# A change to a kernel

A Trainium2 kernel in raw Bass. Each change is traced through the code before it is run; then its result is given, and at the end why.

## The inputs

From the reference program:

~~~python
kernel_name = 'mk_hybrid_d1_jaxref_r4_9d0803'
~~~

The reference program's inputs, by name, type and shape:

~~~text
L0_attn_a_x: float32 [2, 2048, 256]
L0_attn_a_Wq: float32 [256, 256]
L0_attn_a_bq: float32 [256]
L0_attn_a_Wk: float32 [256, 64]
L0_attn_a_bk: float32 [64]
L0_attn_a_Wv: float32 [256, 64]
L0_attn_a_bv: float32 [64]
L0_attn_a_Wo: float32 [256, 256]
L0_attn_a_bo: float32 [256]
L0_attn_b_Wq: float32 [256, 256]
L0_attn_b_Wk: float32 [256, 256]
L0_attn_b_Wv: float32 [256, 256]
L0_attn_b_Wo: float32 [256, 256]
L0_attn_b_Wg1: float32 [256, 16]
L0_attn_b_Wg2: float32 [16, 256]
L0_attn_b_ln_w: float32 [256]
L0_attn_b_ln_b: float32 [256]
L0_ffn_cn_w1: float32 [256, 256]
L0_ffn_cn_b1: float32 [256]
L0_ffn_cn_w2: float32 [256, 128]
L0_ffn_cn_b2: float32 [128]
L0_ffn_cn_w3: float32 [128, 64]
L0_ffn_cn_b3: float32 [64]
L0_ffn_cn_w4: float32 [64, 1]
L0_ffn_cn_b4: float32 [1]
L0_ffn_gc_w1: float32 [256, 128]
L0_ffn_gc_b1: float32 [128]
L0_ffn_gc_w2: float32 [128, 64]
L0_ffn_gc_b2: float32 [64]
L0_ffn_gc_w3: float32 [64, 1]
L0_ffn_gc_b3: float32 [1]
L0_ffn_adaptive_range: float32 [1]
~~~

## The kernel

This version passes the check below. Parts that the changes do not touch are left out, as marked.

~~~python
from contextlib import ExitStack
import numpy as np
import concourse.bass as bass
from concourse import mybir
F32 = mybir.dt.float32
BF16 = mybir.dt.bfloat16
ACT = mybir.ActivationFunctionType
ALU = mybir.AluOpType
AX_X = mybir.AxisListType.X
P = 128
BATCH, SEQ, DIM = 2, 2048, 256
TOKENS = BATCH * SEQ
KT = DIM // P
CH = 512
NCH = TOKENS // CH
HEADS, KV_HEADS, HD = 16, 4, 16
GROUP = HEADS // KV_HEADS
KVD = KV_HEADS * HD
EPS = 1e-5
CPG = SEQ // CH
NKV = BATCH * KV_HEADS
STEPS = NKV * CPG
KTILES = SEQ // P
UNITS = KTILES * GROUP
MAXU = GROUP * (CH // P) * 2
Q_STACK = ((0, 3), (0, 2), (0, 1))
K_STACK = ((0, 3), (1, 2), (2, 1))
ROWS = 6 * HD
ROWS_M = ROWS + 2
LOADED = 16 * (len(Q_STACK) + len(K_STACK))
CYCLES = 3
FN = CYCLES * NCH
AHEAD = 16
MAXMM = 2 * MAXU
TURN = 2
LAG = 3
TILES = TOKENS // P
TPB = SEQ // P
HPK = P // HD
def hybrid_block(nc, x, wq, bq, wk, bk, wv, bv, wo, bo, lq, lk, lv, lo, g1, g2, ln_w, ln_b,
                 c1, d1, c2, d2, c3, d3, c4, d4, e1, f1, e2, f2, e3, f3, ar,
                 ident_in, cos_in, sin_in, causal_in, head_in, diag_in, sign_in, out):
    with ExitStack() as ctx:
        def sb(name, shape, dt=F32):
            return ctx.enter_context(nc.sbuf_tensor(name, shape, dt))
        def sem(name):
            return ctx.enter_context(nc.semaphore(name))
        q_scr = nc.dram_tensor("q_scr", [STEPS, 3, HD, GROUP, CH], BF16, kind="Internal").ap()
        k_scr = nc.dram_tensor("k_scr", [NKV, 3, HD, SEQ], BF16, kind="Internal").ap()
        o_scr = nc.dram_tensor("o_scr", [STEPS, GROUP, 32, CH], F32, kind="Internal").ap()
        inv_scr = nc.dram_tensor("inv_scr", [STEPS * GROUP, CH], F32, kind="Internal").ap()
        ps = ctx.enter_context(nc.psum_tensor("ps", [P, 8, CH], F32))
        XT = sb("XT", [P, KT, TOKENS])
        YT = sb("YT", [P, KT, TOKENS])
# ... lines 55 to 77 left out
        causal = sb("causal", [P, P])
# ... lines 79 to 84 left out
        def col(v):
            return v.rearrange("(p a) -> p a", a=1)
        def tiled(w):
            return w.rearrange("(k p) n -> p k n", p=P)
# ... lines 89 to 126 left out
        WORK = 13 * 1024
        work = sb("work", [P, WORK])
        at = [0]
        def take(*shape, dt=F32):
            n = int(np.prod(shape))
            words = n if dt == F32 else n // 2
            ap = work[:, at[0]:at[0] + words]
            at[0] += words
            assert at[0] <= WORK, at[0]
            if dt != F32:
                ap = ap.bitcast(dt)
            names = "abcd"[:len(shape)]
            return ap.rearrange(f"p ({' '.join(names)}) -> p {' '.join(names)}", **dict(zip(names, shape)))
# ... lines 140 to 156 left out
        v_r, gate = take(2, DIM), take(2, DIM)
        k_t, q_t = take(2, KT, P), take(2, KT, P)
        q_x = take(KT, HPK, P)
        e_m = take(HEADS, P)
        s_x = take(HEADS, 32)
        o_t = take(CH)
        o_r, o_n = take(2, DIM), take(2, DIM)
# ... lines 164 to 171 left out
        names = """w_ld consts c_dve x_tr x_eva x_evd ln_mean ln_cent ln_sq ln_var ln_std ln_rec ln_out
            p_mm p_act p_res p_mid p_low p_val v_ones kb_ones a_mm a_max a_fin a_tr
            nm_hi nm_lo m_ld qk_mm exp_ok pv_mm o_ev v_st den_ld den_inv inv_st o_norm o_mm
            o_res f_sum f_g f_ga f_cb f_h1 f_a1 f_h2 f_a2 f_h3 f_a3 f_z f_th f_cs f_tw f_up f_out
            l_hm l_hg l_ys l_qk l_vg l_silu l_v l_gate l_rt l_rope l_t l_kt l_qt l_qx l_e l_em
            l_o l_s l_sx l_oe l_ot l_r l_gt l_bn l_mv l_ve l_rs l_n l_y l_ye l_w l_x
            y_tr y_eva y_evd """.split()
        S = {n: sem(n) for n in names}
        (w_ld, consts, c_dve, x_tr, x_eva, x_evd, ln_mean, ln_cent, ln_sq, ln_var, ln_std, ln_rec, ln_out,
         p_mm, p_act, p_res, p_mid, p_low, p_val, v_ones, kb_ones, a_mm, a_max, a_fin, a_tr,
         nm_hi, nm_lo, m_ld, qk_mm, exp_ok, pv_mm, o_ev, v_st, den_ld, den_inv, inv_st, o_norm, o_mm,
         o_res, f_sum, f_g, f_ga, f_cb, f_h1, f_a1, f_h2, f_a2, f_h3, f_a3, f_z, f_th, f_cs, f_tw, f_up, f_out,
         l_hm, l_hg, l_ys, l_qk, l_vg, l_silu, l_v, l_gate, l_rt, l_rope, l_t, l_kt, l_qt, l_qx, l_e, l_em,
         l_o, l_s, l_sx, l_oe, l_ot, l_r, l_gt, l_bn, l_mv, l_ve, l_rs, l_n, l_y, l_ye, l_w, l_x,
         y_tr, y_eva, y_evd, ) = [S[n] for n in names]
        x_ld, p_st, qa_ld, qb_ld, o_st, o_ld, y_st = (
            [sem(f"{n}{p}") for p in range(2)] for n in ("x_ld", "p_st", "qa_ld", "qb_ld", "o_st", "o_ld", "y_st"))
        def ch(c):
            return slice(c * CH, (c + 1) * CH)
        def wait(eng, s, value):
            if not isinstance(value, int) or value > 0:
                eng.wait_ge(s, value)
        block = ctx.enter_context(nc.Block())
        @block.sync
# ... lines 196 to 217 left out
            def load(q_dst, k_dst, p, s, done):
                done = done[p]
                row = 0
                for first, n in Q_STACK:
                    sp.dma_start(q_dst[row:row + n * HD, p],
                                 q_scr[s, 0:n].rearrange("r d j n -> (r d) j n")).then_inc(done, 16)
                    row += n * HD
                row = 0
                for first, n in K_STACK:
                    sp.dma_start(k_dst[row:row + n * HD, p],
                                 k_scr[s // CPG, first:first + 1].broadcast_to((n, HD, SEQ))).then_inc(done, 16)
                    row += n * HD
            def leave(s, p, more):
                if more:
                    sp.wait_ge(nm_lo, s + 2)
                    for r in range(2):
                        sp.dma_start(qb[ROWS + r:ROWS + r + 1, 1 - p].rearrange("p j n -> p (j n)"),
                                     negm[:, r, :]).then_inc(m_ld, 16)
                sp.wait_ge(o_ev, s + 1)
                sp.dma_start(o_scr[s].rearrange("j r n -> (j r) n"), o_sb[:, p, :]).then_inc(o_st[p], 16)
            def refill(s, p):
                load(qb, kb, p, s + 2, qb_ld)
            def refill_max(s, p):
                sp.wait_ge(a_tr, s + 1)
                load(qa, ka, p, s + 2, qa_ld)
# ... lines 243 to 286 left out
        def _(pe):
            mm = pe.matmul
            def layer_norm(k, ready):
                for c in range(NCH + 1):
                    if c < NCH:
                        ready(c)
                        wait(pe, ln_cent, k * NCH + c - 1)
                        for kt in range(KT):
                            m = mm(ps[:, 4 + c % 2, :], ones[:], XT[:, kt, ch(c)], start=kt == 0, stop=kt == KT - 1)
                        m.then_inc(ln_mean, 1)
                    if c >= 1:
                        v = c - 1
                        pe.wait_ge(ln_sq, k * NCH + v + 1)
                        wait(pe, ln_std, k * NCH + v - 1)
                        for kt in range(KT):
                            m = mm(ps[:, 6 + v % 2, :], ones[:], sq[:, v % 2, kt, :], start=kt == 0, stop=kt == KT - 1)
                        m.then_inc(ln_var, 1)
# ... lines 304 to 314 left out
            def x_ready(c):
                pe.wait_ge(x_eva, c + 1)
                pe.wait_ge(x_evd, c + 1)
# ... lines 318 to 350 left out
            def max_transpose(s):
                pe.wait_ge(a_fin, s + 1)
                pe.transpose(ps[0:MAXU // 2, 2, 0:P], mxq[:], ident[:]).then_inc(a_tr, 1)
            def step(i, p, ahead):
                s = 2 * i + p
                def sums(t):
                    pe.wait_ge(exp_ok, UNITS * s + GROUP * (t + 1))
                    if t == 0:
                        pe.wait_ge(v_st, s + 1)
                        wait(pe, o_ev, s)
                    for j in range(GROUP):
                        m = mm(ps[32 * j:32 * j + 32, 7, :], vst[:, p, t, :], prob[:, (GROUP * t + j) % 8, :],
                               start=t == 0, stop=t == KTILES - 1)
                    m.then_inc(pv_mm, 1)
                def maxima(k):
                    n = k + AHEAD
                    if n < MAXMM and ahead >= 1:
                        max_mm(i + p, 1 - p, n)
                    if n >= MAXMM and ahead >= 2:
                        max_mm(i + 1, p, n - MAXMM)
# ... lines 371 to 409 left out
            def feed_forward(k):
                base = k * FN
                pe.wait_ge(f_sum, k + 1)
                for kt in range(KT):
                    m = mm(ps[:, 0, 0:BATCH], e1_s[:, kt, :], gm[:, kt, :], start=kt == 0, stop=kt == KT - 1)
                m.then_inc(f_g, 1)
                pe.wait_ge(f_ga, 3 * k + 1)
                mm(ps[0:64, 1, 0:BATCH], e2_s[:], gh1[:], start=True, stop=True).then_inc(f_g, 1)
                pe.wait_ge(f_ga, 3 * k + 2)
                mm(ps[:, 2, 0:BATCH], e3_s[:], gh2[0:64, :], start=True, stop=True).then_inc(f_g, 1)
                pe.wait_ge(f_ga, 3 * k + 3)
                def layers(n, c, has):
                    if has(0):
                        if has(-NCH):
                            pe.wait_ge(f_up, base + n - NCH + 1)
                        if has(-1):
                            pe.wait_ge(f_a1, base + n)
                        for mt in range(KT):
                            for kt in range(KT):
                                m = mm(ps[:, mt, :], c1_s[:, kt, mt * P:(mt + 1) * P], YT[:, kt, ch(c)],
                                       start=kt == 0, stop=kt == KT - 1)
                        m.then_inc(f_h1, 1)
                    if has(-1):
                        pe.wait_ge(f_a1, base + n)
                        if has(-2):
                            pe.wait_ge(f_a2, base + n - 1)
                        for kt in range(KT):
                            m = mm(ps[:, 2, :], c2_s[:, kt, :], h1[:, (c - 1) % 2, kt, :], start=kt == 0, stop=kt == KT - 1)
                        m.then_inc(f_h2, 1)
                    if has(-2):
                        pe.wait_ge(f_a2, base + n - 1)
                        if has(-3):
                            pe.wait_ge(f_a3, base + n - 2)
                        mm(ps[0:64, 3, :], c3_s[:], h2[:, (c - 2) % 2, :], start=True, stop=True).then_inc(f_h3, 1)
                    if has(-3):
                        pe.wait_ge(f_a3, base + n - 2)
                        if has(-4):
                            pe.wait_ge(f_th, base + n - 3)
                        mm(ps[:, 4, :], c4_s[0:64, :], h3[0:64, (c - 3) % 2, :], start=True, stop=True).then_inc(f_z, 1)
                for n in range(NCH):
                    layers(n, n, lambda d: n + d >= 0)
                with pe.Fori(1, CYCLES) as cy:
                    for c in range(NCH):
                        layers(cy * NCH + c, c, lambda d: True)
                for n in range(FN, FN + LAG):
                    layers(n, n % NCH, lambda d: n + d < FN)
# ... lines 456 to 466 left out
                    m = mm(ps[0:HD, c % 2, :], g1_s[:, kt, :], YT[:, kt, ch(c)], start=kt == 0, stop=kt == KT - 1)
                m.then_inc(l_hm, 1)
            pe.wait_ge(l_hg, NCH)
            def project(n, p):
                pe.wait_ge(l_ys, n + 1)
                wait(pe, l_silu, n)
                for kt in range(KT):
                    m = mm(ps[:, 0, :], y_st8[:, p, kt, :], lqk_s[:, kt, :], start=kt == 0, stop=kt == KT - 1)
                m.then_inc(l_qk, 1)
                wait(pe, l_v, n)
                wait(pe, l_gate, n)
                for kt in range(KT):
                    mm(ps[:, 1, 0:DIM], y_st8[:, p, kt, :], lv_s[:, kt, :], start=kt == 0, stop=kt == KT - 1)
                mm(ps[:, 1, DIM:2 * DIM], hg_tile[:, p, :], g2_s[:], start=True, stop=True).then_inc(l_vg, 1)
            def turn(n, p):
                pe.wait_ge(l_rope, n + 1)
                wait(pe, l_kt, n)
                wait(pe, l_qt, n)
                wait(pe, l_qx, n)
                wait(pe, l_ye, n - 1)
                for i in range(2 * KT):
                    m = pe.transpose(ps[:, 2, i * P:(i + 1) * P], qk_r[:, p, i * P:(i + 1) * P], ident[:])
                m.then_inc(l_t, 1)
            def energy(n, p, kt):
                if kt == 0:
                    pe.wait_ge(l_kt, n + 1)
                    pe.wait_ge(l_qx, n + 1)
                wait(pe, l_em, KT * n + kt)
                for half in range(2):
                    m = mm(ps[:, 3 + half, :], k_t[:, p, kt, :], q_x[:, kt, 4 * half:4 * half + 4, :], start=True, stop=True)
                m.then_inc(l_e, 1)
            def attend(n, p, first):
                pe.wait_ge(l_qt, n + 1)
                pe.wait_ge(l_sx, n + 1)
                wait(pe, l_oe, n)
                for g in range(4):
                    mm(ps[:, 6, g * P:(g + 1) * P], s_x[:, 4 * g:4 * g + 4, :], q_t[:, p, g // 2, :],
                       start=g == 0, stop=False, skip_group_check=True)
                pe.wait_ge(l_em, KT * (n + 1))
                for g in range(4):
                    for j in range(4):
                        h = 4 * g + j
                        m = mm(ps[32 * j:32 * j + HD, 6, g * P:(g + 1) * P], v_r[:, p, h * HD:(h + 1) * HD], e_m[:, h, :],
                               start=False, stop=g == 3, skip_group_check=True)
                m.then_inc(l_o, 1)
                for kt in range(KT):
                    m = mm(ps[:, 5, kt * P:(kt + 1) * P], qk_r[:, p, DIM + kt * P:DIM + (kt + 1) * P],
                           v_r[:, p, kt * P:(kt + 1) * P], start=first and kt == 0, stop=kt == KT - 1, skip_group_check=True)
                m.then_inc(l_s, 1)
            def rows(n):
                pe.wait_ge(l_oe, n + 1)
                wait(pe, l_x, n)
                for g in range(4):
                    m = pe.transpose(ps[:, 7, g * P:(g + 1) * P], o_t[:, g * P:(g + 1) * P], ident[:])
                m.then_inc(l_ot, 1)
            def norm_turn(n, p):
                pe.wait_ge(l_n, n + 1)
                pe.wait_ge(l_kt, n + 2 if n_more(n) else n + 1)
                pe.wait_ge(l_qt, n + 2 if n_more(n) else n + 1)
                pe.wait_ge(l_qx, n + 2 if n_more(n) else n + 1)
                for kt in range(KT):
                    m = pe.transpose(ps[:, 2, kt * P:(kt + 1) * P], o_n[:, p, kt * P:(kt + 1) * P], ident[:])
                m.then_inc(l_y, 1)
            def n_more(n):
                return not isinstance(n, int) or n < TILES - 1
            def out_proj(n, p):
                pe.wait_ge(l_ye, n + 1)
                pe.wait_ge(l_r, n + 1)
                for mt in range(KT):
                    for kt in range(KT):
                        m = mm(ps[:, 7, mt * P:(mt + 1) * P], lo_s[:, kt, mt * P:(mt + 1) * P], on_t[:, p, kt, :],
                               start=kt == 0, stop=kt == KT - 1)
                m.then_inc(l_w, 1)
            def tile(n, p, first, last, begin=False):
                if not last:
                    project(n + 1, 1 - p)
                energy(n, p, 0)
                if not begin:
                    norm_turn(n - 1, 1 - p)
                energy(n, p, 1)
                if not begin:
                    out_proj(n - 1, 1 - p)
                if not last:
                    turn(n + 1, 1 - p)
                attend(n, p, first)
                rows(n)
            project(0, 0)
            turn(0, 0)
            for b in range(BATCH):
                t0 = b * TPB
                tile(t0, 0, True, False, begin=b == 0)
                with pe.Fori(0, TPB // 2 - 1) as i:
                    tile(t0 + 2 * i + 1, 1, False, False)
                    tile(t0 + 2 * i + 2, 0, False, False)
                tile(t0 + TPB - 1, 1, False, b == BATCH - 1)
            norm_turn(TILES - 1, 1)
            out_proj(TILES - 1, 1)
            pe.wait_ge(l_em, KT * TILES)
            pe.wait_ge(l_oe, TILES)
            pe.wait_ge(l_x, TILES)
            layer_norm(3, lambda c: pe.wait_ge(l_x, 4 * (c + 1)))
            pe.wait_ge(ln_std, 4 * NCH)
            pe.wait_ge(ln_cent, 4 * NCH)
# ... lines 570 to 582 left out
        def _(act):
# ... lines 584 to 588 left out
            def layer_norm(k):
                for c in range(NCH + 1):
                    if c < NCH:
                        act.wait_ge(ln_cent, k * NCH + c + 1)
                        wait(act, ln_var, k * NCH + c - 1)
                        fn(sq[:, c % 2], YT[:, :, ch(c)], ACT.Square).then_inc(ln_sq, 1)
                    if c >= 1:
                        v = c - 1
                        act.wait_ge(ln_var, k * NCH + v + 1)
                        wait(act, ln_rec, k * NCH + v - 1)
                        fn(std[:, v % 2, :], ps[:, 6 + v % 2, :], ACT.Sqrt, bias=eps[:]).then_inc(ln_std, 1)
# ... lines 600 to 629 left out
            def feed_forward(k):
                base = k * FN
                act.wait_ge(f_g, 3 * k + 1)
                fn(gh1[:], ps[:, 0, 0:BATCH], ACT.Gelu, bias=bias[:, F1:F1 + 1], scale=1.0 / SEQ).then_inc(f_ga, 1)
                act.wait_ge(f_g, 3 * k + 2)
                fn(gh2[0:64, :], ps[0:64, 1, 0:BATCH], ACT.Gelu, bias=bias[0:64, F2:F2 + 1]).then_inc(f_ga, 1)
                act.wait_ge(f_g, 3 * k + 3)
                fn(gth[:], ps[:, 2, 0:BATCH], ACT.Tanh, bias=half_b[:, 1:2], scale=0.5).then_inc(f_ga, 1)
                def layers(n, c, has):
                    if has(0):
                        act.wait_ge(f_h1, base + n + 1)
                        if has(-2):
                            act.wait_ge(f_h2, base + n - 1)
                        for mt in range(KT):
                            m = fn(h1[:, c % 2, mt, :], ps[:, mt, :], ACT.Gelu, bias=bias[:, D1 + mt:D1 + mt + 1])
                        m.then_inc(f_a1, 1)
                    if has(-1):
                        act.wait_ge(f_h2, base + n)
                        if has(-3):
                            act.wait_ge(f_h3, base + n - 2)
                        fn(h2[:, (c - 1) % 2, :], ps[:, 2, :], ACT.Gelu, bias=bias[:, D2:D2 + 1]).then_inc(f_a2, 1)
                    if has(-2):
                        act.wait_ge(f_h3, base + n - 1)
                        if has(-4):
                            act.wait_ge(f_z, base + n - 3)
                        fn(h3[0:64, (c - 2) % 2, :], ps[0:64, 3, :], ACT.Gelu, bias=bias[0:64, D3:D3 + 1]).then_inc(f_a3, 1)
                    if has(-3):
                        act.wait_ge(f_z, base + n - 2)
                        if has(-5):
                            act.wait_ge(f_cs, base + n - 4)
                        fn(th[:, (c - 3) % 2, :], ps[:, 4, :], ACT.Tanh, bias=half_b[:, 0:1], scale=0.5).then_inc(f_th, 1)
                for n in range(NCH):
                    layers(n, n, lambda d: n + d >= 0)
                with act.Fori(1, CYCLES) as cy:
                    for c in range(NCH):
                        layers(cy * NCH + c, c, lambda d: True)
                for n in range(FN, FN + LAG):
                    layers(n, n % NCH, lambda d: n + d < FN)
            feed_forward(0)
            layer_norm(2)
            for c in range(NCH):
                act.wait_ge(l_hm, c + 1)
                act.copy(h_g[:, ch(c)], ps[0:HD, c % 2, :]).then_inc(l_hg, 1)
            def front(n, p):
                act.wait_ge(l_qk, n + 1)
                wait(act, l_rope, n - 1)
                fn(qk_a[:, p, :], ps[:, 0, :], ACT.Silu).then_inc(l_silu, 1)
                act.wait_ge(l_vg, n + 1)
                wait(act, l_s, n - 1)
                act.copy(v_r[:, p, :], ps[:, 1, 0:DIM]).then_inc(l_v, 1)
                wait(act, l_r, n - 1)
                fn(gate[:, p, :], ps[:, 1, DIM:2 * DIM], ACT.Tanh, scale=0.5).then_inc(l_gate, 1)
            def turned(n, p):
                act.wait_ge(l_t, n + 1)
                act.wait_ge(l_qx, n + 1)
                wait(act, l_e, KT * (n - 1))
                act.copy(k_t[:, p].rearrange("p a b -> p (a b)"), ps[:, 2, KT * P:2 * KT * P]).then_inc(l_kt, 1)
                wait(act, l_o, n - 1)
                act.copy(q_t[:, p].rearrange("p a b -> p (a b)"), ps[:, 2, 0:KT * P]).then_inc(l_qt, 1)
            def affine(n, p):
                act.wait_ge(l_y, n + 1)
                wait(act, l_w, n - 1)
                for kt in range(KT):
                    m = fn(on_t[:, p, kt, :], ps[:, 2, kt * P:(kt + 1) * P], ACT.Identity,
                           bias=bias[:, LB + kt:LB + kt + 1], scale=bias[:, LW + kt:LW + kt + 1])
                m.then_inc(l_ye, 1)
            def tile(n, p, last, begin=False):
                if not last:
                    front(n + 1, 1 - p)
                if not begin:
                    affine(n - 1, 1 - p)
                if not last:
                    turned(n + 1, 1 - p)
                act.wait_ge(l_o, n + 1)
                wait(act, l_ot, n)
                act.copy(o_t, ps[:, 6, :]).then_inc(l_oe, 1)
            front(0, 0)
            turned(0, 0)
            tile(0, 0, False, begin=True)
            tile(1, 1, False)
            tile(2, 0, False)
            with act.Fori(1, TILES // 2 - 1) as i:
                tile(2 * i + 1, 1, False)
                tile(2 * i + 2, 0, False)
            tile(TILES - 1, 1, True)
            affine(TILES - 1, 1)
            layer_norm(3)
            feed_forward(1)
            for c in range(NCH):
                act.wait_ge(y_tr, c + 1)
                wait(act, y_st[c % 2], 16 * (c // 2))
                act.copy(x_row[:, c % 2, 0:2].rearrange("p a b -> p (a b)"), ps[:, 2 * (c % 2), :]).then_inc(y_eva, 1)
        @block.vector
        def _(dve):
            dve.memset(ones[:], 1.0 / DIM).then_inc(consts, 1)
            dve.memset(eps[:], EPS).then_inc(consts, 1)
            dve.memset(mhalf[:], -0.5).then_inc(consts, 1)
# ... lines 727 to 740 left out
            def layer_norm(k):
                for c in range(NCH + 1):
                    if c < NCH:
                        dve.wait_ge(ln_mean, k * NCH + c + 1)
                        dve.tensor_tensor(YT[:, :, ch(c)], XT[:, :, ch(c)],
                                          ps[:, 4 + c % 2:5 + c % 2, :].broadcast_to((P, KT, CH)),
                                          ALU.subtract).then_inc(ln_cent, 1)
                    if c >= 1:
                        v = c - 1
                        dve.wait_ge(ln_std, k * NCH + v + 1)
                        dve.reciprocal(rec[:, v % 2, :], std[:, v % 2, :]).then_inc(ln_rec, 1)
                        dve.wait_ge(ln_rec, k * NCH + v + 1)
                        dve.tensor_tensor(YT[:, :, ch(v)], YT[:, :, ch(v)],
                                          rec[:, v % 2:v % 2 + 1, :].broadcast_to((P, KT, CH)),
                                          ALU.mult).then_inc(ln_out, 1)
# ... lines 756 to 816 left out
            def feed_forward(k):
                base = k * FN
                dve.wait_ge(ln_out, (2 * k + 2) * NCH)
                dve.tensor_reduce(gm[:], YT[:].rearrange("p k (b n) -> p k b n", b=BATCH), AX_X, ALU.add).then_inc(f_sum, 1)
                dve.wait_ge(f_ga, 3 * k + 3)
                dve.tensor_scalar(cb[:], gth[:], coup[:, 3:4], coup[:, 2:3], ALU.mult, ALU.add).then_inc(f_cb, 1)
                dve.wait_ge(f_cb, k + 1)
                def update(n, c):
                    p, b = c % 2, c // CPG
                    dve.wait_ge(f_th, base + n + 1)
                    dve.tensor_scalar(cs[:, p, :], th[:, p, :], coup[:, 1:2], cb[:, b:b + 1], ALU.mult, ALU.add).then_inc(f_cs, 1)
                    dve.wait_ge(f_cs, base + n + 1)
                    dve.tensor_tensor(tw[:, p, 0, :], cs[:, p, :], YT[:, 1, ch(c)], ALU.mult)
                    dve.tensor_tensor(tw[:, p, 1, :], cs[:, p, :], YT[:, 0, ch(c)], ALU.mult).then_inc(f_tw, 1)
                    dve.wait_ge(f_tw, base + n + 1)
                    dve.tensor_tensor(YT[:, 0, ch(c)], YT[:, 0, ch(c)], tw[:, p, 0, :], ALU.add)
                    dve.tensor_tensor(YT[:, 1, ch(c)], YT[:, 1, ch(c)], tw[:, p, 1, :], ALU.subtract).then_inc(f_up, 1)
                with dve.Fori(0, CYCLES) as cy:
                    for c in range(NCH):
                        update(cy * NCH + c, c)
                for c in range(NCH):
                    dve.wait_ge(f_up, base + FN - NCH + c + 1)
                    dve.tensor_tensor(XT[:, :, ch(c)], XT[:, :, ch(c)], YT[:, :, ch(c)], ALU.add).then_inc(f_out, 1)
            feed_forward(0)
            dve.wait_ge(f_out, NCH)
            layer_norm(2)
            def halves(ap):
                v = ap.rearrange("p (h a e) -> p h a e", a=2, e=HD // 2)
                return v[:, :, 0, :], v[:, :, 1, :]
            def rope(n, p, t):
                dve.wait_ge(l_silu, n + 1)
                wait(dve, l_s, n - 1)
                wait(dve, l_t, n - 1)
                a, b = halves(qk_a[:, p, :])
                ra, rb = halves(qk_r[:, p, :])
                co = cos_s[:, bass.ds(t, 1), :].broadcast_to((P, 2 * HEADS, HD // 2))
                si = sin_s[:, bass.ds(t, 1), :].broadcast_to((P, 2 * HEADS, HD // 2))
                for i, (u, v) in enumerate(((a, co), (b, si), (b, co), (a, si))):
                    m = dve.tensor_tensor(rt[:, i], u, v, ALU.mult)
                m.then_inc(l_rt, 1)
                dve.wait_ge(l_rt, n + 1)
                dve.tensor_tensor(ra, rt[:, 0], rt[:, 1], ALU.subtract)
                dve.tensor_tensor(rb, rt[:, 2], rt[:, 3], ALU.add).then_inc(l_rope, 1)
            def spread(n, p):
                dve.wait_ge(l_t, n + 1)
                wait(dve, l_e, KT * n)
                for kt in range(KT):
                    m = dve.tensor_tensor(q_x[:, kt], ps[:, 2, kt * P:(kt + 1) * P].rearrange("p (a n) -> p a n", a=1)
                                          .broadcast_to((P, HPK, P)),
                                          head[:].rearrange("p (h a) -> p h a", a=1).broadcast_to((P, HPK, P)), ALU.mult)
                m.then_inc(l_qx, 1)
            def mask(n, kt):
                dve.wait_ge(l_e, KT * n + kt + 1)
                if kt == 0:
                    wait(dve, l_o, n)
                dve.tensor_tensor(e_m[:, HPK * kt:HPK * (kt + 1), :],
                                  ps[:, 3:5, :].rearrange("p a (h n) -> p (a h) n", h=4),
                                  causal[:].rearrange("p (a n) -> p a n", a=1).broadcast_to((P, HPK, P)),
                                  ALU.mult).then_inc(l_em, 1)
            def state(n, reset):
                dve.wait_ge(l_s, n + 1)
                dve.wait_ge(l_o, n + 1)
                dve.wait_ge(l_bn, n + 1)
                if reset:
                    dve.memset(s_x[:, :, 0:HD], 0.0).then_inc(l_sx, 1)
                else:
                    dve.tensor_tensor(s_x[:, :, 0:HD], ps[:, 5, 0:DIM].rearrange("p (h d) -> p h d", h=HEADS),
                                      diag[:], ALU.mult).then_inc(l_sx, 1)
            def normalise(n, p, reset):
                dve.wait_ge(l_gate, n + 1)
                dve.tensor_scalar(gate[:, p, :], gate[:, p, :], 0.5, 0.5, ALU.mult, ALU.add).then_inc(l_gt, 1)
                dve.wait_ge(l_gt, n + 1)
                dve.wait_ge(l_ot, n + 1)
                dve.tensor_tensor(o_r[:, p, :].rearrange("p (h d) -> p h d", h=HEADS),
                                  ps[:, 7, :].rearrange("p (h r) -> p h r", r=32)[:, :, 0:HD],
                                  gate[:, p, :].rearrange("p (h d) -> p h d", h=HEADS), ALU.mult).then_inc(l_r, 1)
                dve.wait_ge(l_r, n + 1)
                dve.bn_stats(stats[:], o_r[:, p, :]).then_inc(l_bn, 1)
                state(n, reset)
                dve.bn_aggr(mv[:, p, :], stats[:]).then_inc(l_mv, 1)
                dve.wait_ge(l_mv, n + 1)
                dve.tensor_scalar(var_e[:, p:p + 1], mv[:, p, 1:2], EPS, None, ALU.add).then_inc(l_ve, 1)
                wait(dve, l_y, n - 1)
                dve.wait_ge(l_rs, n + 1)
                dve.tensor_scalar(o_n[:, p, :], o_r[:, p, :], mv[:, p, 0:1], rstd[:, p:p + 1],
                                  ALU.subtract, ALU.mult).then_inc(l_n, 1)
            def residual(n):
                dve.wait_ge(l_w, n + 1)
                dve.tensor_tensor(XT[:, :, bass.ds(n * P, P)], XT[:, :, bass.ds(n * P, P)],
                                  ps[:, 7, 0:DIM].rearrange("p (k n) -> p k n", k=KT), ALU.add).then_inc(l_x, 1)
            def tile(n, p, t, reset=False, last=False, begin=False):
                if not last:
                    rope(n + 1, 1 - p, t)
                mask(n, 0)
                mask(n, 1)
                if not begin:
                    residual(n - 1)
                if not last:
                    spread(n + 1, 1 - p)
                normalise(n, p, reset)
            rope(0, 0, 0)
            spread(0, 0)
            dve.memset(s_x, 0.0).then_inc(l_sx, 1)
            for b in range(BATCH):
                t0 = b * TPB
                tile(t0, 0, 1, begin=b == 0)
                with dve.Fori(0, TPB // 2 - 1) as i:
                    tile(t0 + 2 * i + 1, 1, 2 * i + 2)
                    tile(t0 + 2 * i + 2, 0, 2 * i + 3)
                tile(t0 + TPB - 1, 1, 0, reset=True, last=b == BATCH - 1)
            residual(TILES - 1)
            dve.wait_ge(l_x, TILES)
            layer_norm(3)
            feed_forward(1)
# ... lines 931 to 935 left out
        def _(pool):
            pool.wait_ge(p_val, NCH)
            for p in range(2):
                pool.wait_ge(p_st[p], 16 * 15 * NCH // 2)
            def values(s, p):
                wait(pool, pv_mm, KTILES * (s - 1))
                pool.tensor_copy(vst[:, p].rearrange("p t d -> p (t d)"),
                                 vals[:, s // CPG].rearrange("p t d -> p (t d)")).then_inc(v_st, 1)
            values(0, 0)
            values(1, 1)
            with pool.Fori(1, STEPS // 2) as i:
                values(2 * i, 0)
                values(2 * i + 1, 1)
            pool.wait_ge(ln_out, 3 * NCH)
            pool.wait_ge(l_hg, NCH)
            def columns(n, p):
                wait(pool, l_vg, n - 1)
                pool.tensor_copy(hg_tile[:, p, :], h_g[:, bass.ds(n * P, P)])
                pool.tensor_copy(y_st8[:, p], YT[:, :, bass.ds(n * P, P)]).then_inc(l_ys, 1)
            def root(n, p):
                pool.wait_ge(l_ve, n + 1)
                wait(pool, l_n, n - 1)
                pool.tensor_tensor(rstd[:, p:p + 1], var_e[:, p:p + 1], mhalf[:], ALU.pow).then_inc(l_rs, 1)
            columns(0, 0)
            columns(1, 1)
            root(0, 0)
            columns(2, 0)
            root(1, 1)
            columns(3, 1)
            with pool.Fori(1, TILES // 2 - 1) as i:
                root(2 * i, 0)
                columns(2 * i + 2, 0)
                root(2 * i + 1, 1)
                columns(2 * i + 3, 1)
            root(TILES - 2, 0)
            root(TILES - 1, 1)
_INS = ['L0_attn_a_x', 'L0_attn_a_Wq', 'L0_attn_a_bq', 'L0_attn_a_Wk', 'L0_attn_a_bk', 'L0_attn_a_Wv',
        'L0_attn_a_bv', 'L0_attn_a_Wo', 'L0_attn_a_bo', 'L0_attn_b_Wq', 'L0_attn_b_Wk', 'L0_attn_b_Wv',
        'L0_attn_b_Wo', 'L0_attn_b_Wg1', 'L0_attn_b_Wg2', 'L0_attn_b_ln_w', 'L0_attn_b_ln_b',
# ... lines 975 to 977 left out
def shape_constants():
    f = np.float32
    inv_freq = (f(1.0) / f(10000.0) ** (np.arange(0, HD, 2, dtype=f) / f(HD))).astype(f)
    ang = (np.arange(SEQ, dtype=f)[:, None] * inv_freq[None, :]).astype(f)
    feature = np.arange(P)[:, None]
    return {
        "ident": np.eye(P, dtype=f), "cos": np.cos(ang).astype(f), "sin": np.sin(ang).astype(f),
        "causal": np.triu(np.ones((P, P), f)),
        "head": (feature // HD == np.arange(HPK)[None, :]).astype(f),
        "diag": (feature // HD == np.arange(DIM)[None, :] // HD % HPK).astype(f),
        "sign": np.where(feature < 64, 1.0, -1.0).astype(f),
    }
def lay_out(inputs):
    a = {n: np.ascontiguousarray(np.asarray(inputs[n])) for n in _INS}
    w = a["L0_attn_a_Wo"].reshape(GROUP, KV_HEADS, HD, DIM)
    a["L0_attn_a_Wo"] = np.ascontiguousarray(w.transpose(1, 0, 2, 3).reshape(DIM, DIM))
    return a
def kernel(**inputs):
# ... lines 996 to 1002 left out
    for name, a in named.items():
        arrays[f"in_{name}_dram"] = a
        args.append(nc.dram_tensor(f"in_{name}_dram", a.shape, _mybir.dt.from_np(a.dtype), kind="ExternalInput").ap())
    args.append(nc.dram_tensor("out_0_dram", (BATCH, SEQ, DIM), F32, kind="ExternalOutput").ap())
# ... lines 1007 to 1010 left out
~~~

## The check

Each version is built for the chip and then run in the instruction-level simulator with its race detector on. The run must end, and the outputs must be finite and agree with the reference within bounds. A version can fail by a data race, a semaphore race, a deadlock, NaN or inf, wrong values, a read of memory that it has not written, or a refusal by the build. The simulator fills memory that was never written with NaN and refuses most reads of bytes that still belong to an earlier tile.

## Change 1, to the kernel above

~~~diff
--- before.py
+++ after.py
@@ -174,7 +174,7 @@
             nm_hi nm_lo m_ld qk_mm exp_ok pv_mm o_ev v_st den_ld den_inv inv_st o_norm o_mm
             o_res f_sum f_g f_ga f_cb f_h1 f_a1 f_h2 f_a2 f_h3 f_a3 f_z f_th f_cs f_tw f_up f_out
             l_hm l_hg l_ys l_qk l_vg l_silu l_v l_gate l_rt l_rope l_t l_kt l_qt l_qx l_e l_em
-            l_o l_s l_sx l_oe l_ot l_r l_gt l_bn l_mv l_ve l_rs l_n l_y l_ye l_w l_x
+            l_o l_s l_sx l_oe l_ot l_r l_bn l_mv l_ve l_rs l_n l_y l_ye l_w l_x
             y_tr y_eva y_evd """.split()
         S = {n: sem(n) for n in names}
         (w_ld, consts, c_dve, x_tr, x_eva, x_evd, ln_mean, ln_cent, ln_sq, ln_var, ln_std, ln_rec, ln_out,
@@ -182,12 +182,27 @@
          nm_hi, nm_lo, m_ld, qk_mm, exp_ok, pv_mm, o_ev, v_st, den_ld, den_inv, inv_st, o_norm, o_mm,
          o_res, f_sum, f_g, f_ga, f_cb, f_h1, f_a1, f_h2, f_a2, f_h3, f_a3, f_z, f_th, f_cs, f_tw, f_up, f_out,
          l_hm, l_hg, l_ys, l_qk, l_vg, l_silu, l_v, l_gate, l_rt, l_rope, l_t, l_kt, l_qt, l_qx, l_e, l_em,
-         l_o, l_s, l_sx, l_oe, l_ot, l_r, l_gt, l_bn, l_mv, l_ve, l_rs, l_n, l_y, l_ye, l_w, l_x,
+         l_o, l_s, l_sx, l_oe, l_ot, l_r, l_bn, l_mv, l_ve, l_rs, l_n, l_y, l_ye, l_w, l_x,
          y_tr, y_eva, y_evd, ) = [S[n] for n in names]
         x_ld, p_st, qa_ld, qb_ld, o_st, o_ld, y_st = (
             [sem(f"{n}{p}") for p in range(2)] for n in ("x_ld", "p_st", "qa_ld", "qb_ld", "o_st", "o_ld", "y_st"))
         def ch(c):
             return slice(c * CH, (c + 1) * CH)
+        def is_tile(m):
+            return not isinstance(m, int) or 0 <= m < TILES
+        def through_tiles(eng, visit):
+            for n in range(4):
+                visit(n, n % 2, n + 2)
+            with eng.Fori(0, (TPB - 6) // 2) as i:
+                visit(2 * i + 4, 0, 2 * i + 6)
+                visit(2 * i + 5, 1, 2 * i + 7)
+            for n in range(TPB - 2, TPB + 2):
+                visit(n, n % 2, n + 2 - TPB)
+            with eng.Fori(0, (TPB - 4) // 2) as i:
+                visit(2 * i + TPB + 2, 0, 2 * i + 4)
+                visit(2 * i + TPB + 3, 1, 2 * i + 5)
+            for n in range(TILES - 2, TILES + 2):
+                visit(n, n % 2, 0)
         def wait(eng, s, value):
             if not isinstance(value, int) or value > 0:
                 eng.wait_ge(s, value)
@@ -467,12 +482,13 @@
                     m = mm(ps[0:HD, c % 2, :], g1_s[:, kt, :], YT[:, kt, ch(c)], start=kt == 0, stop=kt == KT - 1)
                 m.then_inc(l_hm, 1)
             pe.wait_ge(l_hg, NCH)
-            def project(n, p):
+            def project_qk(n, p):
                 pe.wait_ge(l_ys, n + 1)
                 wait(pe, l_silu, n)
                 for kt in range(KT):
                     m = mm(ps[:, 0, :], y_st8[:, p, kt, :], lqk_s[:, kt, :], start=kt == 0, stop=kt == KT - 1)
                 m.then_inc(l_qk, 1)
+            def project_vg(n, p):
                 wait(pe, l_v, n)
                 wait(pe, l_gate, n)
                 for kt in range(KT):
@@ -483,26 +499,27 @@
                 wait(pe, l_kt, n)
                 wait(pe, l_qt, n)
                 wait(pe, l_qx, n)
-                wait(pe, l_ye, n - 1)
+                wait(pe, l_ye, n - 2)
                 for i in range(2 * KT):
                     m = pe.transpose(ps[:, 2, i * P:(i + 1) * P], qk_r[:, p, i * P:(i + 1) * P], ident[:])
                 m.then_inc(l_t, 1)
-            def energy(n, p, kt):
-                if kt == 0:
+            def energy(n, p, quarter):
+                kt, half = quarter // 2, quarter % 2
+                if quarter == 0:
                     pe.wait_ge(l_kt, n + 1)
                     pe.wait_ge(l_qx, n + 1)
-                wait(pe, l_em, KT * n + kt)
-                for half in range(2):
-                    m = mm(ps[:, 3 + half, :], k_t[:, p, kt, :], q_x[:, kt, 4 * half:4 * half + 4, :], start=True, stop=True)
-                m.then_inc(l_e, 1)
+                wait(pe, l_em, 4 * n + quarter - 1)
+                mm(ps[:, 3 + half, :], k_t[:, p, kt, :], q_x[:, kt, 4 * half:4 * half + 4, :],
+                   start=True, stop=True).then_inc(l_e, 1)
             def attend(n, p, first):
                 pe.wait_ge(l_qt, n + 1)
                 pe.wait_ge(l_sx, n + 1)
+                pe.wait_ge(l_v, n + 1)
                 wait(pe, l_oe, n)
                 for g in range(4):
                     mm(ps[:, 6, g * P:(g + 1) * P], s_x[:, 4 * g:4 * g + 4, :], q_t[:, p, g // 2, :],
                        start=g == 0, stop=False, skip_group_check=True)
-                pe.wait_ge(l_em, KT * (n + 1))
+                pe.wait_ge(l_em, 4 * (n + 1))
                 for g in range(4):
                     for j in range(4):
                         h = 4 * g + j
@@ -515,53 +532,53 @@
                 m.then_inc(l_s, 1)
             def rows(n):
                 pe.wait_ge(l_oe, n + 1)
-                wait(pe, l_x, n)
+                wait(pe, l_x, n - 1)
                 for g in range(4):
                     m = pe.transpose(ps[:, 7, g * P:(g + 1) * P], o_t[:, g * P:(g + 1) * P], ident[:])
                 m.then_inc(l_ot, 1)
             def norm_turn(n, p):
                 pe.wait_ge(l_n, n + 1)
-                pe.wait_ge(l_kt, n + 2 if n_more(n) else n + 1)
-                pe.wait_ge(l_qt, n + 2 if n_more(n) else n + 1)
-                pe.wait_ge(l_qx, n + 2 if n_more(n) else n + 1)
+                turns = min(n + 3, TILES) if isinstance(n, int) else n + 3
+                pe.wait_ge(l_kt, turns)
+                pe.wait_ge(l_qt, turns)
+                pe.wait_ge(l_qx, turns)
                 for kt in range(KT):
                     m = pe.transpose(ps[:, 2, kt * P:(kt + 1) * P], o_n[:, p, kt * P:(kt + 1) * P], ident[:])
                 m.then_inc(l_y, 1)
-            def n_more(n):
-                return not isinstance(n, int) or n < TILES - 1
             def out_proj(n, p):
                 pe.wait_ge(l_ye, n + 1)
-                pe.wait_ge(l_r, n + 1)
+                pe.wait_ge(l_r, min(n + 2, TILES) if isinstance(n, int) else n + 2)
                 for mt in range(KT):
                     for kt in range(KT):
                         m = mm(ps[:, 7, mt * P:(mt + 1) * P], lo_s[:, kt, mt * P:(mt + 1) * P], on_t[:, p, kt, :],
                                start=kt == 0, stop=kt == KT - 1)
                 m.then_inc(l_w, 1)
-            def tile(n, p, first, last, begin=False):
-                if not last:
-                    project(n + 1, 1 - p)
-                energy(n, p, 0)
-                if not begin:
+            def pipeline(n, p, place):
+                if is_tile(n):
+                    energy(n, p, 0)
+                    energy(n, p, 1)
+                if is_tile(n - 1):
+                    rows(n - 1)
+                if is_tile(n):
+                    energy(n, p, 2)
+                    energy(n, p, 3)
+                if is_tile(n + 2):
+                    project_qk(n + 2, p)
+                if is_tile(n + 1):
+                    turn(n + 1, 1 - p)
+                    project_vg(n + 1, 1 - p)
+                if is_tile(n):
+                    attend(n, p, isinstance(n, int) and n % TPB == 0)
+                if is_tile(n - 2):
+                    out_proj(n - 2, p)
+                if is_tile(n - 1):
                     norm_turn(n - 1, 1 - p)
-                energy(n, p, 1)
-                if not begin:
-                    out_proj(n - 1, 1 - p)
-                if not last:
-                    turn(n + 1, 1 - p)
-                attend(n, p, first)
-                rows(n)
-            project(0, 0)
+            project_qk(0, 0)
+            project_qk(1, 1)
             turn(0, 0)
-            for b in range(BATCH):
-                t0 = b * TPB
-                tile(t0, 0, True, False, begin=b == 0)
-                with pe.Fori(0, TPB // 2 - 1) as i:
-                    tile(t0 + 2 * i + 1, 1, False, False)
-                    tile(t0 + 2 * i + 2, 0, False, False)
-                tile(t0 + TPB - 1, 1, False, b == BATCH - 1)
-            norm_turn(TILES - 1, 1)
-            out_proj(TILES - 1, 1)
-            pe.wait_ge(l_em, KT * TILES)
+            project_vg(0, 0)
+            through_tiles(pe, pipeline)
+            pe.wait_ge(l_em, 4 * TILES)
             pe.wait_ge(l_oe, TILES)
             pe.wait_ge(l_x, TILES)
             layer_norm(3, lambda c: pe.wait_ge(l_x, 4 * (c + 1)))
@@ -670,19 +687,20 @@
             for c in range(NCH):
                 act.wait_ge(l_hm, c + 1)
                 act.copy(h_g[:, ch(c)], ps[0:HD, c % 2, :]).then_inc(l_hg, 1)
-            def front(n, p):
+            def queries_keys(n, p):
                 act.wait_ge(l_qk, n + 1)
                 wait(act, l_rope, n - 1)
                 fn(qk_a[:, p, :], ps[:, 0, :], ACT.Silu).then_inc(l_silu, 1)
+            def values_gate(n, p):
                 act.wait_ge(l_vg, n + 1)
                 wait(act, l_s, n - 1)
-                act.copy(v_r[:, p, :], ps[:, 1, 0:DIM]).then_inc(l_v, 1)
+                fn(v_r[:, p, :], ps[:, 1, 0:DIM], ACT.Copy, scale=0.5).then_inc(l_v, 1)
                 wait(act, l_r, n - 1)
                 fn(gate[:, p, :], ps[:, 1, DIM:2 * DIM], ACT.Tanh, scale=0.5).then_inc(l_gate, 1)
             def turned(n, p):
                 act.wait_ge(l_t, n + 1)
                 act.wait_ge(l_qx, n + 1)
-                wait(act, l_e, KT * (n - 1))
+                wait(act, l_e, 4 * (n - 1))
                 act.copy(k_t[:, p].rearrange("p a b -> p (a b)"), ps[:, 2, KT * P:2 * KT * P]).then_inc(l_kt, 1)
                 wait(act, l_o, n - 1)
                 act.copy(q_t[:, p].rearrange("p a b -> p (a b)"), ps[:, 2, 0:KT * P]).then_inc(l_qt, 1)
@@ -693,26 +711,23 @@
                     m = fn(on_t[:, p, kt, :], ps[:, 2, kt * P:(kt + 1) * P], ACT.Identity,
                            bias=bias[:, LB + kt:LB + kt + 1], scale=bias[:, LW + kt:LW + kt + 1])
                 m.then_inc(l_ye, 1)
-            def tile(n, p, last, begin=False):
-                if not last:
-                    front(n + 1, 1 - p)
-                if not begin:
+            def pipeline(n, p, place):
+                if is_tile(n + 2):
+                    queries_keys(n + 2, p)
+                if is_tile(n + 1):
+                    turned(n + 1, 1 - p)
+                    values_gate(n + 1, 1 - p)
+                if is_tile(n):
+                    act.wait_ge(l_o, n + 1)
+                    wait(act, l_ot, n)
+                    act.copy(o_t, ps[:, 6, :]).then_inc(l_oe, 1)
+                if is_tile(n - 1):
                     affine(n - 1, 1 - p)
-                if not last:
-                    turned(n + 1, 1 - p)
-                act.wait_ge(l_o, n + 1)
-                wait(act, l_ot, n)
-                act.copy(o_t, ps[:, 6, :]).then_inc(l_oe, 1)
-            front(0, 0)
+            queries_keys(0, 0)
+            queries_keys(1, 1)
             turned(0, 0)
-            tile(0, 0, False, begin=True)
-            tile(1, 1, False)
-            tile(2, 0, False)
-            with act.Fori(1, TILES // 2 - 1) as i:
-                tile(2 * i + 1, 1, False)
-                tile(2 * i + 2, 0, False)
-            tile(TILES - 1, 1, True)
-            affine(TILES - 1, 1)
+            values_gate(0, 0)
+            through_tiles(act, pipeline)
             layer_norm(3)
             feed_forward(1)
             for c in range(NCH):
@@ -847,6 +862,7 @@
                 dve.wait_ge(l_silu, n + 1)
                 wait(dve, l_s, n - 1)
                 wait(dve, l_t, n - 1)
+                wait(dve, l_rope, n)
                 a, b = halves(qk_a[:, p, :])
                 ra, rb = halves(qk_r[:, p, :])
                 co = cos_s[:, bass.ds(t, 1), :].broadcast_to((P, 2 * HEADS, HD // 2))
@@ -859,43 +875,42 @@
                 dve.tensor_tensor(rb, rt[:, 2], rt[:, 3], ALU.add).then_inc(l_rope, 1)
             def spread(n, p):
                 dve.wait_ge(l_t, n + 1)
-                wait(dve, l_e, KT * n)
+                wait(dve, l_e, 4 * n)
                 for kt in range(KT):
                     m = dve.tensor_tensor(q_x[:, kt], ps[:, 2, kt * P:(kt + 1) * P].rearrange("p (a n) -> p a n", a=1)
                                           .broadcast_to((P, HPK, P)),
                                           head[:].rearrange("p (h a) -> p h a", a=1).broadcast_to((P, HPK, P)), ALU.mult)
                 m.then_inc(l_qx, 1)
-            def mask(n, kt):
-                dve.wait_ge(l_e, KT * n + kt + 1)
-                if kt == 0:
+            def mask(n, quarter):
+                dve.wait_ge(l_e, 4 * n + quarter + 1)
+                if quarter == 0:
                     wait(dve, l_o, n)
-                dve.tensor_tensor(e_m[:, HPK * kt:HPK * (kt + 1), :],
-                                  ps[:, 3:5, :].rearrange("p a (h n) -> p (a h) n", h=4),
-                                  causal[:].rearrange("p (a n) -> p a n", a=1).broadcast_to((P, HPK, P)),
+                dve.tensor_tensor(e_m[:, 4 * quarter:4 * quarter + 4, :],
+                                  ps[:, 3 + quarter % 2, :].rearrange("p (h n) -> p h n", h=4),
+                                  causal[:].rearrange("p (a n) -> p a n", a=1).broadcast_to((P, 4, P)),
                                   ALU.mult).then_inc(l_em, 1)
             def state(n, reset):
                 dve.wait_ge(l_s, n + 1)
                 dve.wait_ge(l_o, n + 1)
-                dve.wait_ge(l_bn, n + 1)
                 if reset:
                     dve.memset(s_x[:, :, 0:HD], 0.0).then_inc(l_sx, 1)
                 else:
                     dve.tensor_tensor(s_x[:, :, 0:HD], ps[:, 5, 0:DIM].rearrange("p (h d) -> p h d", h=HEADS),
                                       diag[:], ALU.mult).then_inc(l_sx, 1)
-            def normalise(n, p, reset):
+            def gated(n, p):
                 dve.wait_ge(l_gate, n + 1)
-                dve.tensor_scalar(gate[:, p, :], gate[:, p, :], 0.5, 0.5, ALU.mult, ALU.add).then_inc(l_gt, 1)
-                dve.wait_ge(l_gt, n + 1)
                 dve.wait_ge(l_ot, n + 1)
-                dve.tensor_tensor(o_r[:, p, :].rearrange("p (h d) -> p h d", h=HEADS),
-                                  ps[:, 7, :].rearrange("p (h r) -> p h r", r=32)[:, :, 0:HD],
-                                  gate[:, p, :].rearrange("p (h d) -> p h d", h=HEADS), ALU.mult).then_inc(l_r, 1)
+                dve.scalar_tensor_tensor(out=o_r[:, p, :].rearrange("p (h d) -> p h d", h=HEADS),
+                                         in0=gate[:, p, :].rearrange("p (h d) -> p h d", h=HEADS), scalar=1.0,
+                                         in1=ps[:, 7, :].rearrange("p (h r) -> p h r", r=32)[:, :, 0:HD],
+                                         op0=ALU.add, op1=ALU.mult).then_inc(l_r, 1)
                 dve.wait_ge(l_r, n + 1)
                 dve.bn_stats(stats[:], o_r[:, p, :]).then_inc(l_bn, 1)
-                state(n, reset)
+            def variance(n, p):
                 dve.bn_aggr(mv[:, p, :], stats[:]).then_inc(l_mv, 1)
                 dve.wait_ge(l_mv, n + 1)
                 dve.tensor_scalar(var_e[:, p:p + 1], mv[:, p, 1:2], EPS, None, ALU.add).then_inc(l_ve, 1)
+            def normalise(n, p):
                 wait(dve, l_y, n - 1)
                 dve.wait_ge(l_rs, n + 1)
                 dve.tensor_scalar(o_n[:, p, :], o_r[:, p, :], mv[:, p, 0:1], rstd[:, p:p + 1],
@@ -904,27 +919,30 @@
                 dve.wait_ge(l_w, n + 1)
                 dve.tensor_tensor(XT[:, :, bass.ds(n * P, P)], XT[:, :, bass.ds(n * P, P)],
                                   ps[:, 7, 0:DIM].rearrange("p (k n) -> p k n", k=KT), ALU.add).then_inc(l_x, 1)
-            def tile(n, p, t, reset=False, last=False, begin=False):
-                if not last:
-                    rope(n + 1, 1 - p, t)
-                mask(n, 0)
-                mask(n, 1)
-                if not begin:
-                    residual(n - 1)
-                if not last:
+            def pipeline(n, p, place):
+                if is_tile(n):
+                    for quarter in range(4):
+                        mask(n, quarter)
+                if is_tile(n - 1):
+                    gated(n - 1, 1 - p)
+                    dve.wait_ge(l_bn, n)
+                if is_tile(n + 1):
                     spread(n + 1, 1 - p)
-                normalise(n, p, reset)
+                if is_tile(n - 1):
+                    variance(n - 1, 1 - p)
+                if is_tile(n) and is_tile(n + 1):
+                    state(n, isinstance(n, int) and n % TPB == TPB - 1)
+                if is_tile(n - 1):
+                    normalise(n - 1, 1 - p)
+                if is_tile(n - 2):
+                    residual(n - 2)
+                if is_tile(n + 2):
+                    rope(n + 2, p, place)
             rope(0, 0, 0)
+            rope(1, 1, 1)
             spread(0, 0)
             dve.memset(s_x, 0.0).then_inc(l_sx, 1)
-            for b in range(BATCH):
-                t0 = b * TPB
-                tile(t0, 0, 1, begin=b == 0)
-                with dve.Fori(0, TPB // 2 - 1) as i:
-                    tile(t0 + 2 * i + 1, 1, 2 * i + 2)
-                    tile(t0 + 2 * i + 2, 0, 2 * i + 3)
-                tile(t0 + TPB - 1, 1, 0, reset=True, last=b == BATCH - 1)
-            residual(TILES - 1)
+            through_tiles(dve, pipeline)
             dve.wait_ge(l_x, TILES)
             layer_norm(3)
             feed_forward(1)
@@ -956,19 +974,20 @@
                 pool.wait_ge(l_ve, n + 1)
                 wait(pool, l_n, n - 1)
                 pool.tensor_tensor(rstd[:, p:p + 1], var_e[:, p:p + 1], mhalf[:], ALU.pow).then_inc(l_rs, 1)
-            columns(0, 0)
-            columns(1, 1)
-            root(0, 0)
-            columns(2, 0)
-            root(1, 1)
-            columns(3, 1)
-            with pool.Fori(1, TILES // 2 - 1) as i:
+            for n in range(3):
+                columns(n, n % 2)
+            for n in range(2):
+                columns(n + 3, 1 - n % 2)
+                root(n, n % 2)
+            with pool.Fori(1, TILES // 2 - 2) as i:
+                columns(2 * i + 3, 1)
                 root(2 * i, 0)
-                columns(2 * i + 2, 0)
+                columns(2 * i + 4, 0)
                 root(2 * i + 1, 1)
-                columns(2 * i + 3, 1)
-            root(TILES - 2, 0)
-            root(TILES - 1, 1)
+            for n in range(TILES - 4, TILES):
+                if is_tile(n + 3):
+                    columns(n + 3, 1 - n % 2)
+                root(n, n % 2)
 _INS = ['L0_attn_a_x', 'L0_attn_a_Wq', 'L0_attn_a_bq', 'L0_attn_a_Wk', 'L0_attn_a_bk', 'L0_attn_a_Wv',
         'L0_attn_a_bv', 'L0_attn_a_Wo', 'L0_attn_a_bo', 'L0_attn_b_Wq', 'L0_attn_b_Wk', 'L0_attn_b_Wv',
         'L0_attn_b_Wo', 'L0_attn_b_Wg1', 'L0_attn_b_Wg2', 'L0_attn_b_ln_w', 'L0_attn_b_ln_b',
~~~

### Trace

1. The hunks, in order.
- Names: `l_gt` is removed from both lists. `is_tile` and `through_tiles` are added.
- PE: `project` splits into `project_qk` (bank 0) and `project_vg` (bank 1). `turn` waits `l_ye` n-2. `energy` works in quarters on banks 3 and 4, with `l_e` and `l_em` at four per tile. `attend` adds `l_v`. `rows` waits `l_x` n-1. `norm_turn` waits n+3, capped. `out_proj` waits `l_r` n+2, capped. The order is a new `pipeline`.
- ACT: `front` splits. `v_r` is scaled by 0.5. The order is new.
- DVE: `rope` adds `l_rope`. `mask` goes by quarter. `state` loses its `l_bn` wait. `normalise` splits into `gated`, `variance` and `normalise`. The order is new.
- Pool: `columns` runs three tiles ahead of `root`.

2. Loop coverage, with TILES 32 and TPB 16. `through_tiles` visits 0..3, then `Fori(0, 5)` gives 4..13, then 14..17, then `Fori(0, 6)` gives 18..29, then 30..33. `place` at n=14 is 0 for `rope(16)`, at n=17 it is 3, and at n=18 it is 4, which is tile 20 minus 16. Tiles 0 and 16 are Python ints, so `first` holds for both. Tile 15 is an int, so the reset fires. Each tile is handled once per stage, except that `state` is not called for tile 31.

3. Is the arithmetic preserved? `v_r` is halved, and both the local part and the state are linear in it, so `o_t` is halved. `gated` forms (tanh + 1) times that, equal to the old 0.5·tanh + 0.5 times the full value. `scalar_tensor_tensor` has one PSUM tensor input (bank 7) and one SBUF input, within the one-PSUM-input limit the Trainium skill gives in "PSUM — Partial Sum Buffer". The removed `l_gt` only guarded the deleted in-place gate update.

4. Banks 3 and 4. `energy(n, quarter)` waits `l_em` 4n+quarter-1. For n=0, quarter 2, that is 1, so mask 0 has left bank 3. For n=1, quarter 0, it is 3, which covers quarter 2 of tile 0. For n=31, quarter 3, it is 126, covering index 125. `mask` quarter 0 waits `l_o` n before it overwrites `e_m`, and `attend` waits 4(n+1). Both directions are covered.

5. `q_x`, `k_t`, `q_t`. `spread(n+1)` waits `l_e` 4(n+1), all of tile n's energies. `turned(n+1)` waits `l_e` 4n for `k_t` and `l_o` n for `q_t`, both tile n-1 and of equal parity. These hold at n=0, where zero waits vanish, and at n=30.

6. Bank 2. `turn(n+1)` waits `l_ye` n-1, so `affine(n-2)` has read. `norm_turn(n-1)` then waits `l_kt`, `l_qt`, `l_qx` n+2, so every reader of `turn(n+1)` is done. At the tail, `turn` no longer runs: does `norm_turn(31)` overtake `affine(30)`? In visit 32 `out_proj(30)` goes first with `wait_ge(l_ye, n + 1)` = 31, and PE reaches `norm_turn(31)` only after it. The same line, with 30, protects `norm_turn(30)`.

7. Banks 0 and 1, and the stage buffers. `project_qk(n+2)` waits `l_silu` n+2; `project_vg(n+1)` waits `l_v` and `l_gate` n+1. `columns(m)` waits `l_vg` m-1, after both readers of the same `y_st8` slot. Pool issues columns 0..2, then 3, root 0, 4, root 1; the loop ends at i=13 with columns 29 and 30; then column 31. `rope(n+2)` waits `l_s` n+1, `l_t` n+1 and `l_rope` n+2. `v_r` waits `l_s` n and `gate` waits `l_r` n. All match parity.

8. Is there a cycle? In visit n, PE's `turn(n+1)` needs `rope(n+1)` from DVE visit n-1. DVE `gated(n-1)` needs `rows(n-1)`, issued before PE's `turn`. `turned(n+1)` needs `spread(n+1)`, which needs `turn(n+1)`. `attend(n)` needs `state(n-1)` from the previous visit. `state(n)` needs `attend(n)`, and `norm_turn(n-1)` needs `normalise(n-1)` after it. `root(n-1)` follows `columns(n+2)`, which needs `l_vg` n+1, met in visit n-1. The prologue, `project_qk(0)`, `project_qk(1)`, `turn(0)`, meets `rope(0)`, `rope(1)`, `spread(0)` without a loop.

9. State and statistics. `state(n)` waits `l_s` and `l_o` n+1, and `attend(n+1)` waits `l_sx` n+2, which protects bank 5 and `s_x`. `dve.wait_ge(l_bn, n)` stands before `variance(n-1)`. `var_e` is rewritten only after `normalise(n-2)` waited `l_rs`. `rstd` waits `l_n` n-1. `o_n` waits `l_y` n-2 and `on_t` waits `l_w` n-2. Each is enough for a two-slot buffer.

10. Bank 7 in the steady state. `rows(n-1)` waits `l_x` n-2, meaning `residual(n-3)` has read what `out_proj(n-3)` wrote. `out_proj(n-2)` then waits `l_r` n, so `gated(n-1)` has read the rows. In visit 10: `rows(9)` waits 8, `out_proj(8)` waits `l_r` 10. The protection of `out_proj(n-2)` against `residual(n-3)` comes only from the `rows` call between them.

11. Bank 7 at the tail. Visit 32: `rows(31)` waits `l_x` 30 (residual 29), `out_proj(30)` writes `ps[:, 7, 0:256]` and raises `l_w` to 31, and `norm_turn(31)` waits `l_n` 32. Visit 33: `is_tile(32)` is false, so there is no `rows`. The next PE write is `out_proj(31)`, again into `ps[:, 7, 0:256]`, with waits `l_ye` 32 and `l_r` min(33, 32) = 32. Does either imply `residual(30)`, the reader of `out_proj(30)`?

12. DVE visit 32 is `gated(31)`, `variance(31)`, `normalise(31)`, `residual(30)`. `l_r` 32 comes from `gated(31)`, before the residual. `l_ye` 32 comes from `affine(31)`, after `norm_turn(31)`, after `l_n` 32 from `normalise(31)`, also before the residual. `residual(30)` raises `l_x` to 31, and PE waits for no such value until `pe.wait_ge(l_x, TILES)`, after `out_proj(31)`. The read of bank 7 by `residual(30)` and the write by `out_proj(31)` are therefore unordered. The old `rows(31)` waited `l_x` 31 and did order them. The Trainium skill, in "PSUM — Partial Sum Buffer", says that TensorE and VectorE on one bank and quadrant at once are a collision.

13. Weighing. Slots, counts and tail caps hold elsewhere, and no cycle, bad operand or arithmetic change appears. The one fault is a write-after-read on bank 7 between the last two tiles. In time the residual may well finish during the transpose and affine, so the numbers could come out right, but no semaphore orders the pair. The forecast is a data race reported on bank 7 in the last visit.

Verdict before the run: it fails with a data race (chance of passing: 10 in 100).

### Result

The version failed with a data race.

~~~text
PsumBankConflict: PSUM bank conflict (core 0): PE WRITE(ps) and the earlier DVE READ(ps) both use PSUM bank 7, partitions 0-31, and nothing orders them: the earlier instruction is DVE instruction #2008 and engine PE is only synchronized with DVE instructions through #2007.
Prior Instruction I-8540 : DVE TensorTensor wait:S[l_w]>=31 out=[dt.float32@XT_set+3840:[[8192, 128], [4096, 2], [1, 128]]] in=[dt.float32@XT_set+3840:[[8192, 128], [4096, 2], [1, 128]], dt.float32@ps_set+3584:[[4096, 128], [1, 256]]] op=AluOpType.add  update:S[l_x]++1
Current Instruction I-4710 :  PE Matmult wait:S[l_r]>=32 out=[dt.float32@ps_set+3584:[[4096, 128], [1, 128]]] in=[dt.float32@work_set+12032:[[13312, 128], [1, 128]], dt.float32@lo_s_set:[[512, 128], [1, 128]]] start_tensor_calc=True stop_tensor_calc=False tile_size=(128, 128) tile_position=(0, 0) 
~~~

## Trying a fix

Steps 11 and 12 found this fault. DVE #2008, waiting `l_w` 31, is `residual(30)`; the PE Matmult waiting `l_r` 32 is `out_proj(31)`, covered only through #2007. A repair must make `out_proj(n)` wait for `l_x` n, on bank 7 itself, not through `rows`.

~~~diff
--- before.py
+++ after.py
@@ -549,4 +549,5 @@
                 pe.wait_ge(l_ye, n + 1)
                 pe.wait_ge(l_r, min(n + 2, TILES) if isinstance(n, int) else n + 2)
+                wait(pe, l_x, n)
                 for mt in range(KT):
                     for kt in range(KT):
~~~

For `out_proj(31)` the new wait is `l_x` 31, raised by `residual(30)`, which needs only `l_w` 31 from the earlier `out_proj(30)`, so no cycle arises. In earlier visits `rows` has already waited for the same count, and `wait` drops the zero for tile 0. The remaining risk is a fault in the last layer norm or later, or wrong values, which the early stop would have hidden; recounting the slots and banks found none. Chance of passing: 93 in 100.

The patched version passed the check.

The run confirms that one wait on `l_x` is enough for the check; the patched version was not run on a chip. The patch cures the fault: only `out_proj(31)` gains order, since `rows` asks for the same count elsewhere, so no planned overlap is lost. The forecast's "needs only `l_w` 31" is too narrow: DVE first runs `gated(31)` to `normalise(31)`, which need `l_ot` 32 and `l_rs` 32, all reachable before `out_proj(31)`. The "must" before the patch is too strict as well: only `out_proj(31)` lacked the order, so a wait there alone would do.

## Why change 1 failed

The deciding rule is that a bank's next writer must be ordered after its last reader. It is in the message, and the Trainium skill agrees in "PSUM — Partial Sum Buffer". Before the change, `wait(pe, l_x, n)` in `rows` supplied that order for every tile, the last one included. The old `l_r` wait in `out_proj(31)` supplied it too, because DVE ran `residual(30)` before the multiply that raised `l_r` to 32; the new DVE order puts `residual(30)` after it. A chip has the same missing order, so harm is possible there; whether the two accesses overlap in time was not run.

The trace in hindsight. The forecast before the first run was right. Steps 11 and 12 decided it. The last sentence of step 10 is false: `rows` is not the only protection there. `out_proj(n-2)` also waits `l_r` n, raised by `gated(n-1)` in DVE visit n, and `residual(n-3)` stands before that in DVE's order, in visit n-1. At `out_proj(31)` both are gone: there is no `rows`, and the cap holds the `l_r` wait at 32, which comes before `residual(30)`. The first result confirms the pair, the bank and the missing order. The pass of the patched version leaves no objection from the check to the places in steps 2 to 9, but says nothing about chip timing.

To carry over. When a software pipeline is reordered and a wait on a shared PSUM bank is relaxed, check the drain visits, where the stage that carried the remaining wait may be skipped or a wait's count capped: each later writer must still wait for the bank's last reader.
